# A change to a kernel

A Trainium2 kernel in raw Bass. Each change is traced through the code before it is run; then its result is given, and at the end why.

## The inputs

From the reference program:

~~~python
kernel_name = 'mk_vit_tower_postln_d1_tok_img256_r4_4946d8'
~~~

The reference program's inputs, by name, type and shape:

~~~text
x: float32 [32, 64, 64, 1]
L0_tok_p_w: float32 [3, 32]
L0_tok_p_b: float32 [32]
L0_tok_fw1: float32 [4, 32, 32, 12, 12, 2]
L0_tok_fw2: float32 [4, 32, 32, 12, 12, 2]
L0_tok_w_w: float32 [4, 32, 32]
L0_tok_w_b: float32 [4, 32]
L0_tok_bn_g: float32 [4, 32]
L0_tok_bn_b: float32 [4, 32]
L0_tok_q_w: float32 [32, 1]
L0_tok_q_b: float32 [1]
L0_attn_Wq: float32 [4, 64, 64]
L0_attn_Wk: float32 [4, 64, 64]
L0_attn_Wv: float32 [4, 64, 64]
L0_attn_Wo: float32 [4, 64, 64]
L0_attn_bo: float32 [4, 64]
L0_attn_ln1_g: float32 [4, 64]
L0_attn_ln1_b: float32 [4, 64]
L0_attn_W1: float32 [4, 64, 256]
L0_attn_b1: float32 [4, 256]
L0_attn_W2: float32 [4, 256, 64]
L0_attn_b2: float32 [4, 64]
L0_attn_ln2_g: float32 [4, 64]
L0_attn_ln2_b: float32 [4, 64]
L0_ffn_sW1: float32 [64, 64]
L0_ffn_sb1: float32 [64]
L0_ffn_sW2: float32 [64, 128]
L0_ffn_sb2: float32 [128]
L0_ffn_sW3: float32 [128, 64]
L0_ffn_sb3: float32 [64]
L0_ffn_eW1: float32 [4, 64, 128]
L0_ffn_eb1: float32 [4, 128]
L0_ffn_eW2: float32 [4, 128, 64]
L0_ffn_eb2: float32 [4, 64]
L0_ffn_eW3: float32 [4, 64, 64]
L0_ffn_eb3: float32 [4, 64]
L0_ffn_gW: float32 [64, 4]
L0_ffn_gb: float32 [4]
~~~

## The kernel

This version passes the check below. Parts that the changes do not touch are left out, as marked.

~~~python
import numpy as np
import concourse.bass as bass
from concourse import mybir
from contextlib import ExitStack
LAYERS = 4
BATCH = 32
S = 64
CH = 32
MODES = 12
Q = 32
P = 128
PAIRS = BATCH // 2
# ... lines 13 to 16 left out
N_TURN = 128 + 128
# ... lines 18 to 33 left out
    for part, s in ((0, 1.0), (1, -1.0)):
# ... lines 35 to 40 left out
    for part in range(2):
        twice[:, part, :, part] = 2.0
    gather = np.zeros((2, 2, CH, MODES // 2, Q))
    for par in range(2):
        for part in range(2):
# ... lines 46 to 97 left out
        for par in range(2):
# ... lines 99 to 122 left out
    one = np.ones(S)
    grid_spec = np.zeros((MODES, 3, 2, 2, Q))
    for f, (fx, fy) in enumerate(((lines, one), (one, lines), (one, one))):
        both = np.einsum("jk,m->mjk", wave_x @ fx, wave_y @ fy)
# ... lines 127 to 159 left out
    for f, row in enumerate((p_w[1], p_w[2], p_b)):
# ... lines 161 to 166 left out
def token_room(room, q, b2):
    at = N_TURN + 256 * q
    return room[S * b2:S * (b2 + 1), at:at + 256].rearrange("p (t y) -> p t y", y=S)
def tower_kernel(nc, pixels, turned, weights, lift_rows, modes, table, grid, grid_spectra, tower_out):
# ... lines 171 to 173 left out
    X_AXIS = mybir.AxisListType.X
# ... lines 175 to 191 left out
    with ExitStack() as ctx:
        def sb(name, shape):
            return ctx.enter_context(nc.sbuf_tensor(name, shape, f32))
        def sem(name):
            return ctx.enter_context(nc.semaphore(name))
        V = sb("V", [P, 16 * BATCH * S])
        MZ = sb("MZ", [P, MODES * 512])
# ... lines 199 to 225 left out
        G = [A[:, 2048 * i:2048 * (i + 1)] for i in range(4)]
# ... lines 227 to 234 left out
        def bank(i, n=1):
            return ps[:, 512 * i:512 * (i + n)]
# ... lines 237 to 252 left out
        s_mask = sem("s_mask")
# ... lines 254 to 372 left out
        def _(act):
            act.wait_ge(s_lift, 3)
            nc.scalar.copy(l_spec, bank(1)[:, 0:3 * P]).then_inc(s_lspec, 1)
            scale, bias = small[:, 0:1], small[:, 1:2]
            def relu(n):
                for k in range(0, 16, 8 if n < 2 else 16):
                    pair = Vk[:, k:k + 8 if n < 2 else 16, P * n:P * (n + 1)]
                    nc.scalar.activation(pair, pair, ACT.Relu, bias=bias, scale=scale).then_inc(s_relu_half if n < 2 and k == 0 else s_relu, 1)
            def squares(i):
                act.wait_ge(s_conv, i + 1)
                two = bank(6 if i < PIECES else 4 * (i % 2), 2)
                nc.scalar.activation(two, two, ACT.Square, bias=small[:, 18:19], accum_out=acc[:, i:i + 1]).then_inc(s_csq, 1)
            for l in range(L):
# ... lines 386 to 391 left out
                for q in range(OCT):
                    for r in range(4):
                        for h in range(2):
                            act.wait_ge(s_U, 2 * (UNITS * l + 4 * q + r) + h + 1)
                            nc.scalar.activation(Vm[:, 2 * h:2 * h + 2, r, 512 * q:512 * (q + 1)],
                                                 bank(half_of_u(q, r) + 2 * h, 2).rearrange("p (m n) -> p m n", m=2),
                                                 ACT.Identity, bias=w_bias[l]).then_inc(s_V, 1)
                act.wait_ge(s_bn, 2 * l + 2)
                nc.scalar.activation(small[:, 10:11], small[:, 3:4], ACT.Sqrt, bias=small[:, 23:24]).then_inc(s_sqrt, 1)
# ... lines 401 to 419 left out
            nc.scalar.copy(flat, bank(4)[:, 0:256]).then_inc(s_stepa, 1)
            act.wait_ge(s_pbias, 1)
            for i in range(0, UNITS, 2):
                act.wait_ge(s_proj, i + 1)
                nc.scalar.activation(A[:, 512 * i:512 * (i + 1)], bank(i % 4), ACT.Identity,
                                     bias=small[:, 14:15], scale=1.0).then_inc(s_ua, 1)
# ... lines 426 to 434 left out
        def _(dve):
            chain = [0]
            def link(ins):
                chain[0] += 1
                ins.then_inc(s_chain, 1)
                dve.wait_ge(s_chain, chain[0])
# ... lines 441 to 454 left out
            for l in range(L):
# ... lines 456 to 469 left out
                def spectra_x(u):
                    dve.wait_ge(s_fx, PAIRS * (l - 1) + 2 * u + 2)
                    src = bank(4 if l == L - 1 else 4 + 2 * (u % 2), 2).rearrange("p (i n) -> p i n", i=2)[:, :, 0:MODES * CH]
                    dst = MZ[:, :].rearrange("p (k i s) -> p i k s", i=PAIRS, s=Q)[:, 2 * u:2 * u + 2]
                    nc.vector.transpose(dst, src.rearrange("p i (c k) -> p i k c", c=CH)).then_inc(s_S, 1)
# ... lines 475 to 492 left out
                for k in range(KYP):
                    dve.wait_ge(s_mix, KYP * l + k + 1)
                    src = bank(2 * (k % 4), 2).rearrange("p (h j b) -> p b h j", h=2, b=BATCH)
                    dst = MZ[:, 1024 * k:1024 * (k + 1)].rearrange("p (b h j) -> p b h j", h=2, j=16)
                    nc.vector.transpose(dst, src).then_inc(s_Z, 1)
# ... lines 498 to 549 left out
                nc.vector.scalar_tensor_tensor(out=small[:, 1:2], in0=small[:, 0:1], scalar=small[:, 5:6], in1=bn_bias[l],
                                               op0=ALU.mult, op1=ALU.add).then_inc(s_norm, 1)
                dve.wait_ge(s_norm, l + 1)
            dve.wait_ge(s_work, 32)
            nc.vector.tensor_tensor(conv_2.rearrange("p (a c) -> p a c", a=2), twice.rearrange("p (a c) -> p a c", a=2),
                                    conv_w[L - 1].unsqueeze(1).broadcast_to([P, 2, CH]), ALU.mult).then_inc(s_twice, 1)
# ... lines 556 to 595 left out
            nc.vector.reduce_sum(acc[:, 49:50], acc[:, 0:47], X_AXIS).then_inc(s_bn, 1)
# ... lines 597 to 603 left out
            nc.vector.scalar_tensor_tensor(out=small[:, 9:10], in0=small[:, 5:6], scalar=-0.25, in1=small[:, 8:9],
                                           op0=ALU.mult, op1=ALU.add).then_inc(s_bn, 1)
# ... lines 606 to 619 left out
            nc.vector.tensor_tensor(m_proj[:, :], pick, bank(1)[:, 0:1].broadcast_to([P, Q]), ALU.mult).then_inc(s_mproj, 1)
# ... lines 621 to 624 left out
            nc.vector.scalar_tensor_tensor(out=small[:, 16:17], in0=small[:, 15:16], scalar=w_bias[l], in1=small[:, 12:13],
                                           op0=ALU.mult, op1=ALU.add).then_inc(s_gain, 1)
            dve.wait_ge(s_pb, 1)
            nc.vector.tensor_scalar(small[:, 14:15], bank(2)[:, 0:1], q_bias, None, ALU.add).then_inc(s_pbias, 1)
            dve.wait_ge(s_pbias, 1)
            for i in range(1, UNITS, 2):
                dve.wait_ge(s_proj, i + 1)
                nc.vector.tensor_scalar(A[:, 512 * i:512 * (i + 1)], bank(i % 4), small[:, 14:15], None, ALU.add).then_inc(s_uv, 1)
# ... lines 633 to 641 left out
        def _(pe):
# ... lines 643 to 654 left out
            for g in range(3):
                for ri in range(2):
                    at = Q * (MODES * ri + 4 * g)
# ... lines 658 to 674 left out
            for l in range(L):
# ... lines 676 to 712 left out
                def convolve(unit, quadrants, banks):
                    q, r = unit // 4, unit % 4
                    for j in range(4):
                        for n, i in enumerate(quadrants):
                            rows = slice(Q * i, Q * (i + 1))
                            last = nc.tensor.matmul(bank(banks + n)[Q * j:Q * (j + 1), :], conv_w[l][rows, :],
                                                    Vm[rows, j, r, 512 * q:512 * (q + 1)], start=True, stop=True,
                                                    tile_position=(Q * i, Q * j))
# ... lines 721 to 770 left out
                for k in range(KYP):
# ... lines 772 to 783 left out
                    for kx in range(MODES):
                        for par in range(2):
                            for kxh in range(2):
# ... lines 787 to 790 left out
                                last = nc.tensor.matmul(out.rearrange("p (i b) -> p i b", b=2),
                                                        W[ky][rows, kx, :], src, start=True, stop=True,
                                                        tile_position=(64 * kxh, 64 * par))
# ... lines 794 to 800 left out
                def inverse_x(quad):
                    base = half_of_x(quad)
                    for k in range(KYP):
                        if quad == 0:
                            pe.wait_ge(s_Z, KYP * l + max(k + 1, 4))
                        for par in range(2):
                            rows = slice(64 * par, 64 * (par + 1))
                            at = 512 * (base + 2 * par) + P * k
# ... lines 809 to 811 left out
                def unit(q, r):
                    base = half_of_u(q, r)
                    def inverse_y(step):
                        for quad in range(2):
                            for h in range(2):
# ... lines 817 to 819 left out
                                at = 512 * (base + i) + 256 * quad + P * h
                                last = nc.tensor.matmul(ps[:, at:at + P], G[(2 * q + quad) % 4][rows, x:x + P], inv_y[rows, :],
                                                        start=step < 2 and quad == 0, stop=step >= 2 and quad == 1,
                                                        tile_position=(64 * h, 0))
# ... lines 824 to 826 left out
                    for half in range(2):
                        for j in range(4):
                            for i in range(4):
# ... lines 830 to 834 left out
                                nc.tensor.matmul(out, kernel, src.rearrange("p (s h n) -> p h s n", s=2, h=2)[:, half],
                                                 start=False, stop=False,
                                                 tile_position=(Q * i, Q * j))
# ... lines 838 to 885 left out
            for i in range(UNITS):
# ... lines 887 to 898 left out
                if i == 8:
                    pe.wait_ge(s_stepa, 2)
                    pe.wait_ge(s_stepv, 1)
                    for part in range(2):
                        for b in range(4):
                            rows, cols = slice(Q * b, Q * b + 2 * MODES), slice(64 * (b % 2), 64 * (b % 2) + 64)
                            last = nc.tensor.matmul(bank(4 + b // 2)[cols, :].rearrange("p (g y) -> p g y", y=S),
                                                    last_x[rows, S * part:S * (part + 1)],
                                                    half_way[rows, :].rearrange("p (g a y) -> p a g y", a=2, y=S)[:, part],
                                                    start=part == 0, stop=part == 1, tile_position=(Q * b, 64 * (b % 2)))
# ... lines 909 to 915 left out
DEPTH = 4
EMB = 64
HEADS = 8
DH = EMB // HEADS
FF = 4 * EMB
TILES = BATCH * S // P
GROUPS = 4
GT = TILES // GROUPS
GP = GT // 2
GH = GT * HEADS
# ... lines 926 to 933 stand in the diff
    out = np.zeros((DEPTH, P, W_LAYER), np.float32)
# ... lines 935 to 945 stand in the diff
            for i, v in enumerate((ln1_g, ln1_b, ln2_g, ln2_b)):
                out[l, rows, W_LN + i] = v[l]
        for c in range(2):
            out[l, :, W_2 + EMB * c:W_2 + EMB * (c + 1)] = W2[l, P * c:P * (c + 1)]
            out[l, :, W_B1 + c] = b1[l, P * c:P * (c + 1)]
    return out
def mixture_layout(sW1, sb1, sW2, sb2, sW3, sb3, eW1, eb1, eW2, eb2, eW3, eb3, gW, gb):
    out = np.zeros((P, E_ALL), np.float32)
    for par in range(2):
        rows = slice(EMB * par, EMB * (par + 1))
# ... lines 956 to 965 left out
    for e in range(EXPERTS):
        out[:, E_2 + EMB * e:E_2 + EMB * (e + 1)] = eW2[e]
        out[:, E_B1 + e] = eb1[e]
        for t in range(TILES):
            at = E_B3 + EMB * (t % 8)
            out[EXPERTS * t + e, at:at + EMB] = eb3[e]
    out[:, E_S3:E_S3 + EMB] = sW3
    out[:, E_SB2] = sb2
# ... lines 974 to 980 stand in the diff
                          axis=1).astype(np.float32)
def token_kernel(nc, tower_out, layers, mixture, table, out):
    f32 = mybir.dt.float32
    ALU = mybir.AluOpType
    ACT = mybir.ActivationFunctionType
    X_AXIS = mybir.AxisListType.X
    SCALE = DH ** -0.25
    G = GROUPS
    NX = TILES * EMB
    spec, room, s_stored, s_u = (KEPT[k] for k in ("spec", "room", "s_out", "s_tokens"))
    with ExitStack() as ctx:
        def sb(name, shape):
            return ctx.enter_context(nc.sbuf_tensor(name, shape, f32))
        def sem(name):
            return ctx.enter_context(nc.semaphore(name))
        u0T = sb("u0T", [P, NX])
        xT = sb("xT", [P, NX])
        sqT = sb("sqT", [P, NX])
        h0T = sb("h0T", [P, NX])
        hT = sb("hT", [P, NX])
        qs = sb("qs", [P, NX])
        qe = sb("qe", [P, NX])
        ks = sb("ks", [P, NX])
# ... lines 1004 to 1010 stand in the diff
        wsum = sb("wsum", [P, DEPTH, 4])
        bcol = sb("bcol", [P, 2 * DEPTH + 1])
        wm = sb("wm", [P, E_ALL])
        cst = sb("cst", [P, 3 * P + 2 + EXPERTS])
        dev = sb("dev", [P, TILES])
        rdev = sb("rdev", [P, TILES])
        tiny = sb("tiny", [P, 2 + 4 * DEPTH + 3])
        st = sb("st", [P, 12, TILES])
        hst = sb("hst", [P, 4, TILES * HEADS])
        kst = sb("kst", [P, 4, TILES])
        gates = sb("gates", [P, 9, TILES * EXPERTS])
        ps = ctx.enter_context(nc.psum_tensor("tps", [P, 4096], f32))
        zT, zsq, nrm, coT, zb = qs, qe, ke, vs, ks
        ident, own, centre = (cst[:, P * i:P * (i + 1)] for i in range(3))
        mean, prefer = cst[:, 3 * P:3 * P + 2], cst[:, 3 * P + 2:3 * P + 2 + EXPERTS]
        turn, in_order, u0 = room[:, 0:P], room[:, P:2 * P], room[:, N_TURN:N_TURN + NX]
        def bank(g, i, at=0, n=GW):
# ... lines 1028 to 1033 stand in the diff
        s_wm = sem("s_wm")
        s_cst = sem("s_cst")
        s_link = sem("s_link")
        s_utr = sem("s_utr")
        s_uraw = sem("s_uraw")
# ... lines 1039 to 1043 left out
        s_sq = sem("s_sq")
        s_var = sem("s_var")
        s_ln = sem("s_ln")
        s_r = sem("s_r")
        s_rb = sem("s_rb")
        s_tiny = sem("s_tiny")
        s_h0 = sem("s_h0")
# ... lines 1051 to 1057 stand in the diff
        s_vs = sem("s_vs")
        s_krec = sem("s_krec")
        s_qrec = sem("s_qrec")
        s_qn = sem("s_qn")
        s_ktr = sem("s_ktr")
        s_qtr = sem("s_qtr")
        s_kqT = sem("s_kqT")
        s_ctx = sem("s_ctx")
        s_cx = sem("s_cx")
        s_out = sem("s_attn")
        s_oT = sem("s_oT")
        s_wo = sem("s_wo")
# ... lines 1070 to 1111 left out
        HALF = NX // 2
        def mbank(i, n=HALF):
            return ps[:, 512 * (i % 8):512 * (i % 8) + n]
        def hidden_1(i):
            e = (i // 2) % 4
            bias = wm[:, E_B1 + e:E_B1 + e + 1] if i < 16 else wm[:, E_SB1:E_SB1 + 1]
            return h1[:, HALF * i:HALF * (i + 1)], bias
        def hidden_2(i):
            ep = (i // 2) % 2
            bias = wm[:, E_SB2:E_SB2 + 1] if 4 <= i < 8 else wm[:, E_B2 + ep:E_B2 + ep + 1]
            return h2[:, HALF * i:HALF * (i + 1)], bias
# ... lines 1123 to 1129 left out
        def _(sp):
# ... lines 1131 to 1134 left out
            for l in range(1, DEPTH):
                sp.dma_start(wl[:, l, :], layers[l]).then_inc(s_wl[l], 16)
            sp.dma_start(wm[:, :], mixture).then_inc(s_wm, 16)
            for h in range(2):
                sp.wait_ge(s_nrm, h + 1)
                sp.dma_start(out[BATCH // 2 * h:BATCH // 2 * (h + 1)].rearrange("(t b) x y -> (b x) t y", b=2),
                             nrm[:, HALF * h:HALF * (h + 1)].rearrange("p (t y) -> p t y", y=S)).then_inc(s_done, 16)
# ... lines 1142 to 1147 stand in the diff
                    for g in range(G):
                        pool.wait_ge(s_h0, (2 * l + which) * G + g + 1)
                        gain, bias = (wl[:, l, W_LN + 2 * which + i:W_LN + 2 * which + i + 1] for i in range(2))
                        nc.gpsimd.tensor_scalar(part(hT, g), part(h0T, g), gain, bias, ALU.mult, ALU.add).then_inc(s_h, 1)
                    if which == 0:
                        for g in range(G):
                            pool.wait_ge(s_qrec, l * G + g + 1)
                            heads = [P, GH, DH]
                            nc.gpsimd.tensor_tensor(part(qs, g).rearrange("p (h d) -> p h d", d=DH),
# ... lines 1157 to 1162 stand in the diff
        @block.scalar
        def _(act):
            nc.scalar.dma_start(cst[:, :], table).then_inc(s_cst, 16)
            nc.scalar.dma_start(wl[:, 0, :], layers[0]).then_inc(s_wl[0], 16)
            for g in range(G):
                act.wait_ge(s_utr, g + 1)
                nc.scalar.copy(part(h0T, g), bank(g, 0)).then_inc(s_uraw, 1)
            act.wait_ge(s_tiny, 1)
            def deviation(n, ready, done):
                for g in range(G):
                    act.wait_ge(ready, n * G + g + 1)
                    nc.scalar.activation(dev[:, GT * g:GT * (g + 1)], bank(g, 0, 0, GT), ACT.Sqrt,
                                         bias=tiny[:, 0:1]).then_inc(done, 1)
# ... lines 1176 to 1186 left out
                    nc.scalar.activation(part(sqT, g), part(xT if n else u0T, g), ACT.Square).then_inc(s_sq, 1)
            for l in range(DEPTH):
                preload(ACT.Sqrt)
                square(l, 0)
                deviation(2 * l, s_var, s_ln)
                preload(ACT.Exp)
# ... lines 1193 to 1209 stand in the diff
                    nc.scalar.copy(part(oT, g), bank(g, 0)).then_inc(s_oT, 1)
                square(l, 1)
                deviation(2 * l + 1, s_var, s_ln)
                preload(ACT.Gelu)
                for g in range(G):
                    act.wait_ge(s_ff, l * G + g + 1)
                    for c in range(2):
                        nc.scalar.activation(part(gl, g, 4)[:, 2 * GW * c:2 * GW * (c + 1)].rearrange("p (a n) -> p a n", a=2),
                                             bank(g, 0, 0, 1024).rearrange("p (a n) -> p a n", a=2)[:, :, GW * c:GW * (c + 1)],
                                             ACT.Gelu, bias=wl[:, l, W_B1 + c:W_B1 + c + 1]).then_inc(s_gl, 1)
            preload(ACT.Sqrt)
            for g in range(G):
                act.wait_ge(s_x, (2 * DEPTH - 1) * G + g + 1)
                nc.scalar.activation(part(sqT, g), part(xT, g), ACT.Square).then_inc(s_zsq, 1)
            deviation(0, s_zvar, s_zdev)
            preload(ACT.Exp)
            act.wait_ge(s_glog, 1)
            nc.scalar.activation(gates[:, 1, :], gates[:, 0, :], ACT.Exp).then_inc(s_gexp, 1)
            act.wait_ge(s_wm, 16)
            for i in range(18):
                if i == 5:
                    act.wait_ge(s_top, 1)
                    nc.scalar.activation(st[:, 8, :], st[:, 7, :], ACT.Exp).then_inc(s_texp, 1)
                if i not in first_v:
                    act.wait_ge(s_m1, i + 1)
                    dst, bias = hidden_1(i)
                    nc.scalar.activation(dst, mbank(M1 + i), ACT.Relu, bias=bias).then_inc(s_m1a, 1)
            act.wait_ge(s_ctr, 1)
            nc.scalar.copy(coT[:, 0:P], mbank(MT, P)).then_inc(s_coT, 1)
            for i in range(12):
                if i not in second_v:
                    act.wait_ge(s_m2, i + 1)
                    dst, bias = hidden_2(i)
                    nc.scalar.activation(dst, mbank(M2[i]), ACT.Relu, bias=bias).then_inc(s_m2a, 1)
# ... lines 1244 to 1247 left out
            for h in range(2):
                act.wait_ge(s_evar, h + 1)
                nc.scalar.activation(dev[:, 8 * h:8 * (h + 1)], mbank(MV + 3 * h, 8), ACT.Sqrt,
                                     bias=tiny[:, 0:1]).then_inc(s_edev, 1)
        @block.vector
        def _(dve):
            chain = [0]
            def link(ins):
                chain[0] += 1
                ins.then_inc(s_link, 1)
                dve.wait_ge(s_link, chain[0])
            dve.wait_ge(s_cst, 16)
            nc.vector.memset(tiny[:, 0:1], EPS).then_inc(s_tiny, 1)
            for g in range(G):
                dve.wait_ge(s_ucen, g + 1)
# ... lines 1263 to 1274 stand in the diff
                for g in range(G):
                    n = 2 * l + which
                    dve.wait_ge(s_ln, n * G + g + 1)
                    nc.vector.reciprocal(rdev[:, GT * g:GT * (g + 1)], dev[:, GT * g:GT * (g + 1)]).then_inc(s_r, 1)
                for g in range(G):
                    dve.wait_ge(s_rb, n * G + g + 1)
                    nc.vector.tensor_tensor(part(h0T, g), part(xT if n else u0T, g), bank(g, 0), ALU.mult).then_inc(s_h0, 1)
            def residual(l, which, done, b):
                for g in range(G):
                    dve.wait_ge(done, l * G + g + 1)
                    last_one = l == DEPTH - 1 and which
                    if last_one:
                        dve.wait_ge(s_zb, g + 1)
                    nc.vector.scalar_tensor_tensor(out=part(xT, g), in0=bank(g, b), scalar=bcol[:, 2 * l + which:2 * l + which + 1],
                                                   in1=part(zb if last_one else xT if l or which else u0T, g),
                                                   op0=ALU.add, op1=ALU.add).then_inc(s_x, 1)
            def centre_mixture():
                dve.wait_ge(s_wm, 16)
                third = [(wm[:, at:at + EMB * n].rearrange("p (n c) -> p n c", c=EMB), n) for at, n in ((E_3, 2), (E_S3, 1), (E_B3, 8))]
                for i, (w, n) in enumerate(third):
                    total = st[:, i, 0:n]
                    link(nc.vector.reduce_sum(total, w, X_AXIS))
                    nc.vector.scalar_tensor_tensor(out=w, in0=total.unsqueeze(2).broadcast_to([P, n, EMB]), scalar=-1.0 / EMB,
                                                   in1=w, op0=ALU.mult, op1=ALU.add).then_inc(s_scen, 1)
            for l in range(DEPTH):
                scaled(l, 0)
                if l == 0:
# ... lines 1302 to 1315 stand in the diff
                    hsum, hrec = hst[:, 1, GH * g:GH * (g + 1)], hst[:, 2, GH * g:GH * (g + 1)]
                    link(nc.vector.reduce_sum(hsum, q3, X_AXIS))
                    nc.vector.reciprocal(hrec, hsum).then_inc(s_qrec, 1)
                for g in range(G):
                    dve.wait_ge(s_ke, l * G + g + 1)
                    ksum, krec = kst[:, 1, GT * g:GT * (g + 1)], kst[:, 2, GT * g:GT * (g + 1)]
                    link(nc.vector.reduce_sum(ksum, part(ke, g).rearrange("p (i n) -> p i n", n=S), X_AXIS))
# ... lines 1323 to 1335 stand in the diff
                residual(l, 0, s_wo, 1)
                scaled(l, 1)
                if l + 1 < DEPTH:
                    centre_layer(l + 1)
                if l == 0:
                    centre_mixture()
                residual(l, 1, s_ff2, 0)
            for g in range(G):
                dve.wait_ge(s_zdev, g + 1)
                nc.vector.reciprocal(rdev[:, GT * g:GT * (g + 1)], dev[:, GT * g:GT * (g + 1)]).then_inc(s_zr, 1)
            for g in range(G):
                dve.wait_ge(s_zrb, g + 1)
                dve.wait_ge(s_x, (2 * DEPTH - 1) * G + g + 1)
                nc.vector.tensor_tensor(part(hT, g), part(xT, g), bank(g, 0), ALU.mult).then_inc(s_nT, 1)
# ... lines 1350 to 1354 left out
            def spread(i):
                return st[:, i, :].unsqueeze(2).broadcast_to(te)
            dve.wait_ge(s_sb3, 1)
            nc.vector.tensor_copy(bcol[:, 2 * DEPTH:2 * DEPTH + 1], mbank(5, 1)).then_inc(s_sb3, 1)
            link(nc.vector.tensor_tensor(gate(2), mbank(7, TILES * EXPERTS).rearrange("p (t e) -> p t e", e=EXPERTS),
                                         wm[:, E_GB:E_GB + EXPERTS].unsqueeze(1).broadcast_to(te), ALU.add))
            link(nc.vector.reduce_max(st[:, 9, :], gate(2), X_AXIS))
            nc.vector.tensor_tensor(gate(0), gate(2), spread(9), ALU.subtract).then_inc(s_glog, 1)
# ... lines 1363 to 1376 left out
            nc.vector.tensor_tensor(st[:, 7, :], st[:, 10, :], st[:, 9, :], ALU.subtract).then_inc(s_top, 1)
# ... lines 1378 to 1385 left out
            for i in first_v:
                dve.wait_ge(s_m1, i + 1)
                dst, bias = hidden_1(i)
                nc.vector.tensor_scalar(dst, mbank(M1 + i), bias, 0.0, ALU.add, ALU.max).then_inc(s_m1v, 1)
            for half in range(2):
                for n in range(4):
                    i = 8 * half + n
                    dve.wait_ge(s_cs, 2 * half + n // 2 + 1)
                    dve.wait_ge(s_m2a, taken(second_v, i + 1)[1])
                    dst, _ = hidden_2(i)
                    nc.vector.tensor_tensor(dst, dst, mbank(MC[4 * half + n]), ALU.mult).then_inc(s_hs, 1)
                if half == 0:
                    for i in second_v:
                        dve.wait_ge(s_m2, i + 1)
                        dst, bias = hidden_2(i)
                        nc.vector.tensor_scalar(dst, mbank(M2[i]), bias, 0.0, ALU.add, ALU.max).then_inc(s_m2v, 1)
            dve.wait_ge(s_sb3, 2)
            for h in range(2):
                dve.wait_ge(s_m3, h + 1)
                nc.vector.scalar_tensor_tensor(out=zT[:, HALF * h:HALF * (h + 1)], in0=mbank(M3 + h), scalar=bcol[:, 2 * DEPTH:2 * DEPTH + 1],
                                               in1=hT[:, HALF * h:HALF * (h + 1)], op0=ALU.add, op1=ALU.add).then_inc(s_zT, 1)
            for h in range(2):
# ... lines 1408 to 1410 left out
                nc.vector.tensor_tensor(nrm[:, HALF * h:HALF * (h + 1)].rearrange("p (t e) -> p t e", e=EMB),
                                        mbank(MO + h).rearrange("p (t e) -> p t e", e=EMB),
                                        rdev[:, 8 * h:8 * (h + 1)].unsqueeze(2).broadcast_to([P, 8, EMB]), ALU.mult).then_inc(s_nrm, 1)
        @block.tensor
        def _(pe):
# ... lines 1416 to 1428 left out
            def token_variance(g):
                for t in range(GP):
                    last = nc.tensor.matmul(bank(g, 0, 2 * t, 2), part(sqT, g)[:, P * t:P * (t + 1)], mean, start=True, stop=True)
                return last
            def spread_over_features(g):
                for t in range(GP):
                    for par in range(2):
                        r = rdev[:, GT * g + 2 * t + par:GT * g + 2 * t + par + 1].broadcast_to([P, EMB])
                        last = nc.tensor.matmul(bank(g, 0, P * t, P)[EMB * par:EMB * (par + 1), :], r, ident, start=True, stop=True)
# ... lines 1438 to 1445 left out
                    spread_over_features(g).then_inc(s_rb, 1)
            for l in range(DEPTH):
                w = wl[:, l, :]
                variance(l, 0)
                pe.wait_ge(s_wl[l], 16)
                for g in range(G):
# ... lines 1452 to 1491 stand in the diff
                for g in range(G):
# ... lines 1493 to 1507 stand in the diff
                    pe.wait_ge(s_gl, 2 * (l * G + g + 1))
                    for c in range(2):
                        for par in range(2):
                            last = nc.tensor.matmul(bank(g, 0)[EMB * par:EMB * (par + 1), :], w[:, W_2 + EMB * c:W_2 + EMB * (c + 1)],
                                                    part(gl, g, 4)[:, GW * (2 * c + par):GW * (2 * c + par + 1)],
# ... lines 1513 to 1528 left out
            def freed(at):
                was = at - 8
# ... lines 1531 to 1538 left out
            def first_layer(i):
# ... lines 1540 to 1544 left out
                if i < 16:
                    half, e, par = i // 8, (i // 2) % 4, i % 2
# ... lines 1547 to 1564 left out
            nc.tensor.transpose(mbank(MT, P), gates[:, 7:9, :].rearrange("p a n -> p (a n)"), ident).then_inc(s_ctr, 1)
            def second_layer(i):
                half, ep, par = i // 8, (i // 2) % 2, i % 2
# ... lines 1568 to 1575 left out
            def shared_second(i):
                half, par = (i - 4) // 2, i % 2
# ... lines 1578 to 1580 left out
                nc.tensor.matmul(mbank(M2[i]), wm[rows, E_S2:E_S2 + P], h1[rows, HALF * (16 + half):HALF * (17 + half)],
                                 start=True, stop=True, tile_position=(EMB * par, 0)).then_inc(s_m2, 1)
            def tile_of(half, par, n):
                return 8 * half + 2 * n + par
            def spread_gates(half):
                for ep in range(2):
                    for par in range(2):
                        freed(MC[4 * half + 2 * ep + par])
                    for n in range(4):
                        for par in range(2):
                            at = EMB * par + Q * half
# ... lines 1592 to 1609 left out
            for half in range(2):
                freed(M3 + half)
                pe.wait_ge(s_hs, 4 * (half + 1))
                dst = [mbank(M3 + half)[EMB * par:EMB * (par + 1), :] for par in range(2)]
                for ep in range(2):
                    for par in range(2):
                        at = HALF * (8 * half + 2 * ep + par)
                        nc.tensor.matmul(dst[par], wm[:, E_3 + EMB * ep:E_3 + EMB * (ep + 1)], h2[:, at:at + HALF], start=ep == 0, stop=False)
                for par in range(2):
                    at = HALF * (4 + 2 * half + par)
                    nc.tensor.matmul(dst[par], wm[:, E_S3:E_S3 + EMB], h2[:, at:at + HALF], start=False, stop=False)
                rows = slice(Q * half, Q * (half + 1))
                for n in range(4):
                    for par in range(2):
                        at = E_B3 + EMB * (tile_of(half, par, n) % 8)
# ... lines 1625 to 1666 left out
~~~

## The check

Each version is built for the chip and then run in the instruction-level simulator with its race detector on. The run must end, and the outputs must be finite and agree with the reference within bounds. A version can fail by a data race, a semaphore race, a deadlock, NaN or inf, wrong values, a read of memory that it has not written, or a refusal by the build. The simulator fills memory that was never written with NaN and refuses most reads of bytes that still belong to an earlier tile. The race detector takes semaphore waits and drains, with what follows from them, as order. Queue order serves between TensorE's matmuls and transposes, except in the row-tile case below; on another engine it does not order a compute instruction's write after an earlier compute instruction's read, whatever the distance. It also counts as data races, when nothing orders them, two engines on one PSUM bank and 32-partition quadrant, reads included; two matmuls from different row tiles of one tiling mode into one bank and quadrant; and two Pool instructions in which different Q7 cores both read or both write the same 16 partitions, the cores being counted from each operand's start partition. A wait on an engine's compute instruction covers its earlier compute instructions. Most reads of SBUF or PSUM bytes last written under another tensor's name are refused, padding included.

## Change 1, to the kernel above

~~~diff
--- before.py
+++ after.py
@@ -926,8 +926,8 @@
 GW = GT * EMB
 EXPERTS = 4
 HID = 128
-W_QV, W_K, W_O, W_1, W_2 = 0, 256, 384, 512, 768
-W_LN, W_B1, W_BO, W_LAYER = 896, 900, 902, 904
+W_QV, W_K, W_O, W_1, W_2 = 0, 128, 192, 256, 512
+W_LN, W_B1, W_BO, W_LAYER = 640, 644, 646, 648
 E_1, E_2, E_3, E_S1, E_S2, E_S3 = 0, 512, 768, 896, 1024, 1152
 E_G, E_B1, E_B2, E_SB1, E_SB2, E_GB, E_B3, E_SB3, E_ALL = 1216, 1224, 1228, 1230, 1231, 1232, 1236, 1748, 1749
 def token_layout(Wq, Wk, Wv, Wo, bo, ln1_g, ln1_b, W1, b1, W2, b2, ln2_g, ln2_b):
@@ -935,11 +935,10 @@
     for l in range(DEPTH):
         for par in range(2):
             rows = slice(EMB * par, EMB * (par + 1))
-            cols = EMB * par
-            out[l, rows, W_QV + cols:W_QV + cols + EMB] = Wq[l]
-            out[l, rows, W_QV + P + cols:W_QV + P + cols + EMB] = Wv[l]
-            out[l, rows, W_K + cols:W_K + cols + EMB] = Wk[l]
-            out[l, rows, W_O + cols:W_O + cols + EMB] = Wo[l]
+            out[l, rows, W_QV:W_QV + EMB] = Wq[l]
+            out[l, rows, W_QV + EMB:W_QV + 2 * EMB] = Wv[l]
+            out[l, rows, W_K:W_K + EMB] = Wk[l]
+            out[l, rows, W_O:W_O + EMB] = Wo[l]
             out[l, rows, W_1:W_1 + FF] = W1[l]
             out[l, rows, W_BO] = bo[l]
             out[l, rows, W_BO + 1] = b2[l]
@@ -974,7 +973,7 @@
     out[:, E_GB:E_GB + EXPERTS] = gb
     return out
 def token_constants():
-    own = np.kron(np.eye(2 * HEADS), np.ones((DH, DH)))
+    own = np.tile(np.kron(np.eye(HEADS), np.ones((DH, DH))), (2, 2))
     mean = np.kron(np.eye(2), np.full((EMB, 1), 1.0 / EMB))
     prefer = np.tile(np.arange(EXPERTS, 0.0, -1.0), (P, 1))
     return np.concatenate([np.eye(P), own, np.eye(P) - np.kron(np.eye(2), np.full((EMB, EMB), 1.0 / EMB)), mean, prefer],
@@ -1004,7 +1003,8 @@
         ke = sb("ke", [P, NX])
         kqT = sb("kqT", [P, GROUPS, 2, GW])
         vs = sb("vs", [P, NX])
-        cx = sb("cx", [P, 2 * NX])
+        cx = sb("cx", [P, NX])
+        mask = sb("mask", [P, NX])
         oT = sb("oT", [P, NX])
         gl = sb("gl", [P, 4 * NX])
         wl = sb("wl", [P, DEPTH, W_LAYER])
@@ -1028,6 +1028,8 @@
             return ps[:, 512 * (2 * g + i) + at:512 * (2 * g + i) + at + n]
         def part(a, g, k=1):
             return a[:, k * GW * g:k * GW * (g + 1)]
+        def queries_values(g, i):
+            return bank(g, 0, 0, 512).rearrange("p (a w f) -> p a w f", w=2, f=EMB)[:, :, i]
         def stat(i, g):
             return st[:, i, GT * g:GT * (g + 1)]
         s_wl = [sem(f"s_wl{l}") for l in range(DEPTH)]
@@ -1051,7 +1053,9 @@
         s_h = sem("s_h")
         s_q = sem("s_q")
         s_kv = sem("s_kv")
-        s_kmax = sem("s_kmax")
+        s_kmin = sem("s_kmin")
+        s_wk = sem("s_wk")
+        s_mask = sem("s_mask")
         s_qs = sem("s_qs")
         s_ke = sem("s_ke")
         s_qe = sem("s_qe")
@@ -1142,6 +1146,19 @@
             sp.wait_ge(s_done, 32)
         @block.gpsimd
         def _(pool):
+            def scale_keys(l):
+                pool.wait_ge(s_wl[l], 16)
+                keys = wl[:, l, W_K:W_K + EMB]
+                nc.gpsimd.tensor_scalar(keys, keys, -SCALE, 0.0, ALU.mult, ALU.add).then_inc(s_wk, 1)
+            def own_over_sums(l, g):
+                pool.wait_ge(s_krec, l * G + g + 1)
+                if l:
+                    pool.wait_ge(s_cx, (l - 1) * G + g + 1)
+                each = [P, GT, EMB]
+                nc.gpsimd.tensor_tensor(part(mask, g).rearrange("p (i e) -> p i e", e=EMB),
+                                        own[:, 0:EMB].unsqueeze(1).broadcast_to(each),
+                                        kst[:, 2, GT * g:GT * (g + 1)].unsqueeze(2).broadcast_to(each), ALU.mult).then_inc(s_mask, 1)
+            scale_keys(0)
             for l in range(DEPTH):
                 for which in range(2):
                     pool.wait_ge(s_wl[l], 16)
@@ -1157,6 +1174,10 @@
                                                     part(qe, g).rearrange("p (h d) -> p h d", d=DH),
                                                     hst[:, 2, GH * g:GH * (g + 1)].unsqueeze(2).broadcast_to(heads),
                                                     ALU.mult).then_inc(s_qn, 1)
+                        for g in range(G):
+                            own_over_sums(l, g)
+                        if l + 1 < DEPTH:
+                            scale_keys(l + 1)
             for g in range(G):
                 pool.wait_ge(s_x, (2 * DEPTH - 2) * G + g + 1)
                 nc.gpsimd.tensor_tensor(part(zb, g), part(xT, g), part(u0T, g), ALU.add).then_inc(s_zb, 1)
@@ -1193,17 +1214,17 @@
                 for g in range(G):
                     act.wait_ge(s_qs, l * G + g + 1)
                     nc.scalar.activation(part(qe, g), part(qs, g), ACT.Exp, scale=SCALE).then_inc(s_qe, 1)
-                    act.wait_ge(s_kmax, l * G + g + 1)
+                    act.wait_ge(s_kmin, l * G + g + 1)
                     for i in range(GT):
                         last = nc.scalar.activation(part(ke, g)[:, S * i:S * (i + 1)], bank(g, 1, S * i, S), ACT.Exp,
-                                                    bias=kst[:, 3, GT * g + i:GT * g + i + 1], scale=SCALE)
+                                                    bias=kst[:, 0, GT * g + i:GT * g + i + 1], scale=-1.0)
                     last.then_inc(s_ke, 1)
                 for g in range(G):
-                    nc.scalar.copy(part(vs, g), bank(g, 1, GW)).then_inc(s_vs, 1)
+                    nc.scalar.copy(part(vs, g).rearrange("p (a f) -> p a f", f=EMB), queries_values(g, 1)).then_inc(s_vs, 1)
                 for g in range(G):
                     act.wait_ge(s_ktr, l * G + g + 1)
                     act.wait_ge(s_qtr, l * G + g + 1)
-                    nc.scalar.copy(kqT[:, g].rearrange("p a n -> p (a n)"), bank(g, 0, 0, 2 * GW)).then_inc(s_kqT, 1)
+                    nc.scalar.copy(kqT[:, g].rearrange("p a n -> p (a n)"), bank(g, 1, 0, 2 * GW)).then_inc(s_kqT, 1)
                 preload(ACT.Sqrt)
                 for g in range(G):
                     act.wait_ge(s_out, l * G + g + 1)
@@ -1263,12 +1284,11 @@
                 nc.vector.tensor_copy(part(u0T, g), bank(g, 1)).then_inc(s_u0T, 1)
             def centre_layer(l):
                 dve.wait_ge(s_wl[l], 16)
-                wo = wl[:, l, W_O:W_O + P].rearrange("p (a e) -> p a e", e=EMB)
-                w2 = wl[:, l, W_2:W_2 + P].rearrange("p (a e) -> p a e", e=EMB)
-                for i, w in enumerate((wo, w2)):
-                    total = wsum[:, l, 2 * i:2 * i + 2]
+                for at, n in ((W_O, 1), (W_2, 2)):
+                    w = wl[:, l, at:at + EMB * n].rearrange("p (a e) -> p a e", e=EMB)
+                    total = wsum[:, l, n - 1:2 * n - 1]
                     link(nc.vector.reduce_sum(total, w, X_AXIS))
-                    last = nc.vector.scalar_tensor_tensor(out=w, in0=total.unsqueeze(2).broadcast_to([P, 2, EMB]), scalar=-1.0 / EMB,
+                    last = nc.vector.scalar_tensor_tensor(out=w, in0=total.unsqueeze(2).broadcast_to([P, n, EMB]), scalar=-1.0 / EMB,
                                                           in1=w, op0=ALU.mult, op1=ALU.add)
                     last.then_inc(s_wcen, 1)
             def scaled(l, which):
@@ -1302,14 +1322,14 @@
                     centre_layer(0)
                 for g in range(G):
                     dve.wait_ge(s_q, l * G + g + 1)
-                    hmax, kmax, kshift = hst[:, 0, GH * g:GH * (g + 1)], kst[:, 0, GT * g:GT * (g + 1)], kst[:, 3, GT * g:GT * (g + 1)]
-                    q3 = bank(g, 0, GW).rearrange("p (h d) -> p h d", d=DH)
-                    link(nc.vector.reduce_max(hmax, q3, X_AXIS))
-                    nc.vector.tensor_tensor(part(qs, g).rearrange("p (h d) -> p h d", d=DH), q3,
-                                            hmax.unsqueeze(2).broadcast_to([P, GH, DH]), ALU.subtract).then_inc(s_qs, 1)
+                    hmax, kmin = hst[:, 0, GH * g:GH * (g + 1)], kst[:, 0, GT * g:GT * (g + 1)]
+                    q4 = queries_values(g, 0).rearrange("p a (h d) -> p a h d", d=DH)
+                    most = hmax.rearrange("p (a h) -> p a h", h=HEADS)
+                    link(nc.vector.reduce_max(most, q4, X_AXIS))
+                    nc.vector.tensor_tensor(part(qs, g).rearrange("p (a h d) -> p a h d", h=HEADS, d=DH), q4,
+                                            most.unsqueeze(3).broadcast_to([P, GT, HEADS, DH]), ALU.subtract).then_inc(s_qs, 1)
                     dve.wait_ge(s_kv, l * G + g + 1)
-                    link(nc.vector.reduce_max(kmax, bank(g, 1).rearrange("p (i n) -> p i n", n=S), X_AXIS))
-                    nc.vector.tensor_scalar(kshift, kmax, -SCALE, None, ALU.mult).then_inc(s_kmax, 1)
+                    nc.vector.tensor_reduce(kmin, bank(g, 1).rearrange("p (i n) -> p i n", n=S), X_AXIS, ALU.min).then_inc(s_kmin, 1)
                 for g in range(G):
                     dve.wait_ge(s_qe, l * G + g + 1)
                     q3 = part(qe, g).rearrange("p (h d) -> p h d", d=DH)
@@ -1323,13 +1343,11 @@
                     nc.vector.reciprocal(krec, ksum).then_inc(s_krec, 1)
                 for g in range(G):
                     dve.wait_ge(s_ctx, l * G + g + 1)
-                    dve.wait_ge(s_krec, l * G + g + 1)
-                    for t in range(GP):
-                        for b in range(2):
-                            i = GT * g + 2 * t + b
-                            last = nc.vector.scalar_tensor_tensor(out=cx[:, P * i:P * (i + 1)], in0=bank(g, b, P * t, P),
-                                                                  scalar=kst[:, 2, i:i + 1], in1=own, op0=ALU.mult, op1=ALU.mult)
-                    last.then_inc(s_cx, 1)
+                    dve.wait_ge(s_mask, l * G + g + 1)
+                    found = bank(g, 0, 0, 1024).rearrange("p (b n) -> p b n", b=2)[:, :, 0:GP * EMB]
+                    nc.vector.tensor_tensor(part(cx, g).rearrange("p (t b e) -> p t b e", b=2, e=EMB),
+                                            found.rearrange("p b (t e) -> p t b e", e=EMB),
+                                            part(mask, g).rearrange("p (t b e) -> p t b e", b=2, e=EMB), ALU.mult).then_inc(s_cx, 1)
                 dve.wait_ge(s_bcol, l + 1)
                 nc.vector.tensor_copy(bcol[:, 2 * l:2 * l + 2], bank(3, 1, 0, 2)).then_inc(s_bc, 1)
                 dve.wait_ge(s_bc, l + 1)
@@ -1452,40 +1470,52 @@
                     pe.wait_ge(s_h, 2 * l * G + g + 1)
                     h = part(hT, g)
                     for t in range(GP):
-                        last = nc.tensor.matmul(bank(g, 0, GW)[:, P * t:P * (t + 1)], h[:, P * t:P * (t + 1)],
-                                                w[:, W_QV:W_QV + P], start=True, stop=True)
+                        for par in range(2):
+                            rows = slice(EMB * par, EMB * (par + 1))
+                            last = nc.tensor.matmul(bank(g, 0, P * (2 * t + par), P), h[rows, P * t:P * (t + 1)],
+                                                    w[rows, W_QV:W_QV + P], start=True, stop=True, tile_position=(EMB * par, 0))
                     last.then_inc(s_q, 1)
-                    nc.tensor.matmul(bank(g, 1), w[:, W_K:W_K + P], h, start=True, stop=True)
+                    pe.wait_ge(s_wk, l + 1)
+                    for par in range(2):
+                        rows = slice(EMB * par, EMB * (par + 1))
+                        last = nc.tensor.matmul(bank(g, 1)[rows, :], w[rows, W_K:W_K + EMB], h[rows, :], start=True, stop=True,
+                                                tile_position=(EMB * par, EMB * par))
+                    last.then_inc(s_kv, 1)
+                for g in range(G):
+                    pe.wait_ge(s_ke, l * G + g + 1)
                     for t in range(GP):
-                        last = nc.tensor.matmul(bank(g, 1, GW)[:, P * t:P * (t + 1)], h[:, P * t:P * (t + 1)],
-                                                w[:, W_QV + P:W_QV + 2 * P], start=True, stop=True)
-                    last.then_inc(s_kv, 1)
-                for g in range(G):
-                    pe.wait_ge(s_ke, l * G + g + 1)
-                    pe.wait_ge(s_qs, l * G + g + 1)
-                    for t in range(GP):
-                        last = nc.tensor.transpose(bank(g, 0, P * t, P), part(ke, g)[:, P * t:P * (t + 1)], ident)
+                        last = nc.tensor.transpose(bank(g, 1, P * t, P), part(ke, g)[:, P * t:P * (t + 1)], ident)
                     last.then_inc(s_ktr, 1)
-                for g in range(G):
+                def turn_queries(g):
                     pe.wait_ge(s_qn, l * G + g + 1)
                     for t in range(GP):
-                        last = nc.tensor.transpose(bank(g, 0, GW + P * t, P), part(qs, g)[:, P * t:P * (t + 1)], ident)
+                        last = nc.tensor.transpose(bank(g, 1, GW + P * t, P), part(qs, g)[:, P * t:P * (t + 1)], ident)
                     last.then_inc(s_qtr, 1)
-                for g in range(G):
+                def contexts(g):
                     pe.wait_ge(s_kqT, l * G + g + 1)
                     pe.wait_ge(s_vs, l * G + g + 1)
                     for t in range(GP):
-                        for b in range(2):
-                            rows = slice(S * b, S * (b + 1))
-                            last = nc.tensor.matmul(bank(g, b, P * t, P), kqT[rows, g, 0, P * t:P * (t + 1)],
-                                                    part(vs, g)[rows, P * t:P * (t + 1)], start=True, stop=True,
-                                                    tile_position=(S * b, 0))
+                        for par in range(2):
+                            for b in range(2):
+                                rows, at = slice(S * b, S * (b + 1)), P * t + EMB * par
+                                last = nc.tensor.matmul(bank(g, b, EMB * t, EMB)[EMB * par:EMB * (par + 1), :],
+                                                        kqT[rows, g, 0, at:at + EMB], part(vs, g)[rows, at:at + EMB],
+                                                        start=True, stop=True, tile_position=(S * b, EMB * par))
                     last.then_inc(s_ctx, 1)
+                for g in range(G - 1):
+                    turn_queries(g)
+                contexts(0)
+                turn_queries(G - 1)
+                for g in range(1, G):
+                    contexts(g)
                 for g in range(G):
                     pe.wait_ge(s_cx, l * G + g + 1)
                     for i in range(GT):
-                        last = nc.tensor.matmul(bank(g, 0, S * i, S), part(cx, g, 2)[:, P * i:P * (i + 1)],
-                                                kqT[:, g, 1, S * i:S * (i + 1)], start=True, stop=True)
+                        for par in range(2):
+                            rows = slice(EMB * par, EMB * (par + 1))
+                            last = nc.tensor.matmul(bank(g, 0, S * i, S)[rows, :], part(cx, g)[rows, EMB * i:EMB * (i + 1)],
+                                                    kqT[rows, g, 1, S * i:S * (i + 1)], start=True, stop=True,
+                                                    tile_position=(EMB * par, EMB * par))
                     last.then_inc(s_out, 1)
                 nc.tensor.matmul(bank(3, 1, 0, 2), centre, w[:, W_BO:W_BO + 2], start=True, stop=True).then_inc(s_bcol, 1)
                 pe.wait_ge(s_wcen, 2 * l + 1)
@@ -1493,15 +1523,19 @@
                     pe.wait_ge(s_oT, l * G + g + 1)
                     if g == G - 1:
                         pe.wait_ge(s_bc, l + 1)
-                    nc.tensor.matmul(bank(g, 1), w[:, W_O:W_O + P], part(oT, g), start=True, stop=True).then_inc(s_wo, 1)
+                    for par in range(2):
+                        rows = slice(EMB * par, EMB * (par + 1))
+                        last = nc.tensor.matmul(bank(g, 1)[rows, :], w[rows, W_O:W_O + EMB], part(oT, g)[rows, :],
+                                                start=True, stop=True, tile_position=(EMB * par, EMB * par))
+                    last.then_inc(s_wo, 1)
                 variance(l, 1)
                 for g in range(G):
                     pe.wait_ge(s_h, (2 * l + 1) * G + g + 1)
                     for c in range(2):
-                        for par in range(2):
-                            rows = slice(EMB * par, EMB * (par + 1))
-                            last = nc.tensor.matmul(bank(g, par, GW * c), w[rows, W_1 + P * c:W_1 + P * (c + 1)],
-                                                    part(hT, g)[rows, :], start=True, stop=True, tile_position=(EMB * par, 0))
+                        for par, half in ((0, 0), (1, 1), (0, 1), (1, 0)):
+                            rows, at = slice(EMB * par, EMB * (par + 1)), W_1 + P * c + EMB * half
+                            last = nc.tensor.matmul(bank(g, par, GW * c)[EMB * half:EMB * (half + 1), :], w[rows, at:at + EMB],
+                                                    part(hT, g)[rows, :], start=True, stop=True, tile_position=(EMB * par, EMB * half))
                     last.then_inc(s_ff, 1)
                 pe.wait_ge(s_wcen, 2 * l + 2)
                 for g in range(G):
~~~

### Trace

1. The hunks in order.
   - W_* offsets: W_QV=0, W_K=128, W_O=192, W_1=256, W_2=512, W_LAYER=648. The weights lose their zero off-diagonal blocks.
   - token_layout: Wq, Wv, Wk, Wo stacked per parity on rows 0-63 and 64-127.
   - token_constants: `own` becomes a tiled 64x64 mask.
   - Buffers: cx halves to NX, `mask` [P, NX] is new.
   - queries_values: a view of bank(g, 0).
   - Semaphores: s_kmax goes; s_kmin, s_wk, s_mask arrive.
   - Pool: scale_keys and own_over_sums.
   - ACT: ke with bias kst[:, 0], scale -1; vs from bank(g, 0); kqT from bank(g, 1).
   - DVE: centre_layer sizes, q4 reductions, a min reduction, one product for cx.
   - PE: q/v, k, contexts, attention output, Wo and W1 all with 64-row tiles; the transposes write to bank(g, 1).

2. Constants: TILES = 32*64/128 = 16, GT = 4, GP = 2, GW = 256, GH = 32. Weight spans: QV 0..127, K 128..191, O 192..255, W_1 256..511, W_2 512..639, LN 640..643, B1 644..645, BO 646..647. They tile 648 columns with no overlap. SBUF: cx loses NX columns and mask takes NX, while wl shrinks, so space does not grow.

3. Do the new key sign and shift agree? scale_keys makes Wk := -SCALE*Wk, so bank(g, 1) holds y = -SCALE*k. kmin = min y = -SCALE*max k. `bias=kst[:, 0, ...], scale=-1.0` gives exp(SCALE*k - SCALE*max k), the former value. The values close.

4. scale_keys(0) waits `s_wl[0]` and increments s_wk to 1; PE waits `s_wk, l + 1` = 1 before the first k matmul. scale_keys(l + 1) is issued on Pool after own_over_sums(l, 3), and the increments come in layer order. It writes wl[:, l+1, 128:192], while centre_layer(l+1) on DVE writes 192..255 and 512..639: disjoint bytes. No race there.

5. own_over_sums(0, g) waits s_krec = g+1. That increment follows `reciprocal(krec, ksum)` on DVE, which has waited s_cst, so `own` is loaded. For l > 0 it also waits s_cx, so DVE has finished reading the old mask. DVE waits s_mask before cx, which replaces the removed s_krec wait. The next layer's krec write on DVE comes after that s_mask wait, so the Pool read of kst[:, 2] is over. This hand-off is ordered both ways.

6. centre_layer: (W_O, 1) uses wsum[:, l, 0:1]; (W_2, 2) uses wsum[:, l, 1:3]; w is [P, 1, 64] and [P, 2, 64]. s_wcen still rises twice a layer, matching `2 * l + 1` and `2 * l + 2`.

7. The first PE hunk, by hand for l=0, g=0. The loop is `for t in range(GP): for par in range(2):` with output `bank(g, 0, P * (2 * t + par), P)`.
   - t=0, par=0: rows 0..63 of h and w, tile_position=(0, 0), output bank 0 columns 0..127, partitions 0..127 (128 stationary columns).
   - t=0, par=1: rows 64..127, tile_position=(64, 0), output bank 0 columns 128..255, partitions 0..127.
   - t=1, par=0: tile (0, 0), columns 256..383.
   - t=1, par=1: tile (64, 0), columns 384..511.

   bank(g, 0, at, n) is ps[:, 512*(2g)+at : ...], and `at` reaches 384 with n=128, so all four lie within one 512-word bank.

8. Are the par=0 and par=1 matmuls ordered? Both are 64-row by 128-column tiles, hence one tiling mode, and they sit in different row tiles. They write the same bank on all four quadrants. Disjoint columns do not help: the Trainium skill's PSUM page states that two TensorE writes from different row tiles of one tiling mode into one bank and quadrant raise the collision, and leaves it to software to order them. The only waits are `pe.wait_ge(s_h, 2 * l * G + g + 1)` before the loop and `pe.wait_ge(s_wk, l + 1)` after it; nothing stands between the two. `last.then_inc(s_q, 1)` is attached only after the fourth, and PE does not wait on it inside the loop. Queue order between TensorE instructions does not serve across row tiles under the check. The pair is an unordered PSUM conflict, on every group and every layer: bank 2 at g=1, bank 6 at g=3, again at l=3.

9. Do the other new row-tiled matmuls have the same shape?
   - k: par writes `bank(g, 1)[rows, :]`, rows 0..63 or 64..127, so the quadrants are apart.
   - contexts: row tile b writes `bank(g, b, ...)`, a bank per row tile.
   - Attention output and Wo: row tile par writes `[rows, :]`, quadrants apart.
   - W_1: row tile par writes bank(g, par), in any of the orders (0,0), (1,1), (0,1), (1,0).

   Each of these gives a row tile its own bank or its own quadrants. The q/v loop alone does not. The removed code used K=128 rows there with no row tiles.

10. Remaining PSUM traffic. DVE reads q from bank(g, 0) through s_qs; ACT reads v from the same bank only after its loop waited s_qs for every g, so the two do not meet. ke transposes into bank(g, 1) wait s_ke, which follows s_kmin, so the key readers are done. turn_queries waits s_qn and lands in columns 256..511 of bank(g, 1). The kqT copy waits s_ktr and s_qtr. contexts waits s_kqT and s_vs before overwriting both banks. These close.

11. Does the reordered PE stream deadlock? turn_queries(0..2) need s_qn, from Pool after s_qrec; contexts(0) needs kqT(0) and all of vs(0); both come from ACT without needing turn_queries(3). contexts needs nothing of the mask. DVE's cx(0) waits s_ctx and s_mask, and Pool reaches own_over_sums after its four qn products, which depend only on s_qrec. No cycle.

12. Shapes at cx: found is [P, 2, 512] cut to 128 columns, viewed as [P, 2(t), 2(b), 64]; cx and mask parts are 256 = 2*2*64. One PSUM input only, legal on VectorE. contexts writes bank(g, b) at columns 64*t, t = 0..1, on both partition halves, so every element read has been written. queries_values views 512 as a=4, w=2, f=64, with a = 2t+par, matching step 7.

13. Weighing: arithmetic, shapes, slots and the semaphore waits traced above close. The q/v matmuls with tile positions (0, 0) and (64, 0), back to back into one bank and all quadrants, stay unordered on every schedule, and are met at the first group of layer 0. The forecast is a data race as a PSUM bank conflict between row tiles.

Verdict before the run: it fails with a data race (chance of passing: 4 in 100).

### Result

The version failed with a data race.

~~~text
PsumBankConflict: PSUM bank conflict (core 0): PE WRITE(tps) and the earlier PE WRITE(tps) both use PSUM bank 0, partitions 0-31, and nothing orders them: the earlier instruction is PE instruction #5301 and engine PE is only synchronized with PE instructions through #5288. PSUM collision: two Tensor Engine matmuls from different row tiles (stationary operands at SBUF partitions 0 and 64, tiling mode 64x128) write the same PSUM bank quadrant (partitions 0-127 and 0-127) without ordering. The PE array runs different row tiles of one tiling mode concurrently; on trn2 this is NRT error 1004 (PSUM_COLLISION) at 4 or more fp32 columns per matmul and silently wrong sums at 1-2 columns.
Prior Instruction I-8619 :  PE Matmult wait:S[s_h]>=1 out=[dt.float32@tps_set:[[4096, 128], [1, 128]]] in=[dt.float32@wl_set:[[2592, 64], [1, 128]], dt.float32@hT_set:[[1024, 64], [1, 128]]] start_tensor_calc=True stop_tensor_calc=True tile_size=(64, 128) tile_position=(0, 0) 
Current Instruction I-8620 :  PE Matmult out=[dt.float32@tps_set+128:[[4096, 128], [1, 128]]] in=[dt.float32@wl_set+165888:[[2592, 64], [1, 128]], dt.float32@hT_set+65536:[[1024, 64], [1, 128]]] start_tensor_calc=True stop_tensor_calc=True tile_size=(64, 128) tile_position=(64, 0) 
~~~

## Trying a fix

Step 8 found this. Matmuls I-8619 at `tile_position=(0, 0)` and I-8620 at (64, 0), both in mode 64x128, write `tps` bank 0; the earlier one is #5301, and PE is only synchronized through #5288. The repair tried here makes row tile 64 wait for row tile 0's completion.

~~~diff
--- before.py
+++ after.py
@@ -1054,4 +1054,5 @@
         s_q = sem("s_q")
         s_kv = sem("s_kv")
+        s_q_top = sem("s_q_top")
         s_kmin = sem("s_kmin")
         s_wk = sem("s_wk")
@@ -1470,7 +1471,10 @@
                     pe.wait_ge(s_h, 2 * l * G + g + 1)
                     h = part(hT, g)
-                    for t in range(GP):
-                        for par in range(2):
-                            rows = slice(EMB * par, EMB * (par + 1))
+                    for par in range(2):
+                        rows = slice(EMB * par, EMB * (par + 1))
+                        if par:
+                            last.then_inc(s_q_top, 1)
+                            pe.wait_ge(s_q_top, l * G + g + 1)
+                        for t in range(GP):
                             last = nc.tensor.matmul(bank(g, 0, P * (2 * t + par), P), h[rows, P * t:P * (t + 1)],
                                                     w[rows, W_QV:W_QV + P], start=True, stop=True, tile_position=(EMB * par, 0))
~~~

With `par` outermost, both matmuls of row tile 0 finish before `s_q_top` reaches `l * G + g + 1`, and only then does row tile 64 write the bank. One increment per group keeps the count exact over 16 groups, and the increment precedes its wait, so no deadlock arises. Columns and readers stay the same. The risks are one more semaphore and a second fault later in the layer that the first one hid; neither looks likely. Chance of passing: 85 in 100.

The patched version stopped with an error in the simulator.

~~~text
RuntimeError: Attempt to update semaphore #177 s_sb3 but uncleared and last updated by s_uv
~~~

### A second try, on top of the first

The first try's cause stands: the PSUM conflict no longer stops the run. Its patch fell short, because the semaphore it added brings a new fault. The message says that #177, now `s_sb3`, is updated uncleared after the tower's `s_uv`. One more declaration before `s_sb3` likely moved it onto a number that nothing clears; the allocator and the clearing are not printed. Change 1 itself had turned `s_kmax` into `s_kmin`, `s_wk` and `s_mask`, two more, so dropping `s_q_top` alone may not be enough. The repair tried here returns to the passing version's count and numbering. `s_q` can carry both halves of a group, two increments each. `s_wk` is redundant: Pool issues `scale_keys(l)` before the `s_h` increment that PE awaits. The mask products can count on `s_qn`, whose increments are all Pool's, in program order.

~~~diff
--- before.py
+++ after.py
@@ -1054,8 +1054,5 @@
         s_q = sem("s_q")
         s_kv = sem("s_kv")
-        s_q_top = sem("s_q_top")
         s_kmin = sem("s_kmin")
-        s_wk = sem("s_wk")
-        s_mask = sem("s_mask")
         s_qs = sem("s_qs")
         s_ke = sem("s_ke")
@@ -1151,5 +1148,5 @@
                 pool.wait_ge(s_wl[l], 16)
                 keys = wl[:, l, W_K:W_K + EMB]
-                nc.gpsimd.tensor_scalar(keys, keys, -SCALE, 0.0, ALU.mult, ALU.add).then_inc(s_wk, 1)
+                nc.gpsimd.tensor_scalar(keys, keys, -SCALE, 0.0, ALU.mult, ALU.add)
             def own_over_sums(l, g):
                 pool.wait_ge(s_krec, l * G + g + 1)
@@ -1159,5 +1156,5 @@
                 nc.gpsimd.tensor_tensor(part(mask, g).rearrange("p (i e) -> p i e", e=EMB),
                                         own[:, 0:EMB].unsqueeze(1).broadcast_to(each),
-                                        kst[:, 2, GT * g:GT * (g + 1)].unsqueeze(2).broadcast_to(each), ALU.mult).then_inc(s_mask, 1)
+                                        kst[:, 2, GT * g:GT * (g + 1)].unsqueeze(2).broadcast_to(each), ALU.mult).then_inc(s_qn, 1)
             scale_keys(0)
             for l in range(DEPTH):
@@ -1323,5 +1320,5 @@
                     centre_layer(0)
                 for g in range(G):
-                    dve.wait_ge(s_q, l * G + g + 1)
+                    dve.wait_ge(s_q, 2 * (l * G + g + 1))
                     hmax, kmin = hst[:, 0, GH * g:GH * (g + 1)], kst[:, 0, GT * g:GT * (g + 1)]
                     q4 = queries_values(g, 0).rearrange("p a (h d) -> p a h d", d=DH)
@@ -1345,5 +1342,5 @@
                 for g in range(G):
                     dve.wait_ge(s_ctx, l * G + g + 1)
-                    dve.wait_ge(s_mask, l * G + g + 1)
+                    dve.wait_ge(s_qn, (2 * l + 1) * G + g + 1)
                     found = bank(g, 0, 0, 1024).rearrange("p (b n) -> p b n", b=2)[:, :, 0:GP * EMB]
                     nc.vector.tensor_tensor(part(cx, g).rearrange("p (t b e) -> p t b e", b=2, e=EMB),
@@ -1474,11 +1471,10 @@
                         rows = slice(EMB * par, EMB * (par + 1))
                         if par:
-                            last.then_inc(s_q_top, 1)
-                            pe.wait_ge(s_q_top, l * G + g + 1)
+                            last.then_inc(s_q, 1)
+                            pe.wait_ge(s_q, 2 * (l * G + g) + 1)
                         for t in range(GP):
                             last = nc.tensor.matmul(bank(g, 0, P * (2 * t + par), P), h[rows, P * t:P * (t + 1)],
                                                     w[rows, W_QV:W_QV + P], start=True, stop=True, tile_position=(EMB * par, 0))
                     last.then_inc(s_q, 1)
-                    pe.wait_ge(s_wk, l + 1)
                     for par in range(2):
                         rows = slice(EMB * par, EMB * (par + 1))
@@ -1492,5 +1488,5 @@
                     last.then_inc(s_ktr, 1)
                 def turn_queries(g):
-                    pe.wait_ge(s_qn, l * G + g + 1)
+                    pe.wait_ge(s_qn, 2 * l * G + g + 1)
                     for t in range(GP):
                         last = nc.tensor.transpose(bank(g, 1, GW + P * t, P), part(qs, g)[:, P * t:P * (t + 1)], ident)
~~~

The declarations are again as many as in the passing version, with `s_kmin` in the place of `s_kmax`, so `s_sb3` should return to its old number. Per layer `s_q` rises by 8, two per group, and `s_qn` by 8, four products and then four masks, as the patched waits count. The risks are a left-out wait on `s_q` or `s_qn` with the old counts, and a fault in the mixture part that no run has reached yet. Chance of passing: 86 in 100.

The patched version passed the check.

The pass confirms that the added wait orders the two row tiles and that the semaphore error is gone; the patched version was not run on a chip. The patch cures the fault, but row tile 64 now waits for row tile 0 in each group, so their overlap in the query/value loop is given up. The renumbering is a guess at left-out lines, and no run tested the merged `s_q`, `s_qn` or dropped `s_wk` alone.

## Why change 1 failed

The deciding rule is in the message and in the Trainium skill's PSUM page: matmuls from different row tiles of one tiling mode must not write one bank and quadrant unordered. Before the change, the query and value matmuls each used all 128 rows, so they had no row tiles and queue order served.

The first try showed a second rule: the simulator refuses to update a semaphore number that is uncleared and was last updated under another name. Going back to the passing version's number of semaphores removed that error; which declaration had brought it about was not shown.

A chip would be harmed by the first fault: the PSUM page measured error 1004 at four or more fp32 columns, and here there are 128.

The trace in hindsight. Steps 7 and 8 decided it. Step 9 rightly clears the other row-tiled loops. The first run settled the race but stopped there; the pass of the patched version bears out the closures of steps 10 and 11, though with its own waits in the query/value loop and for the mask. The trace did not weigh the number of semaphores declared, which the first try's run brought up. The race rested on no left-out lines; the cause of the semaphore error does, since the allocation and the clearing are not printed.

To carry over. When a full-row matmul is split into row tiles, check for each pair of row tiles of one mode that they write different PSUM banks or different 32-partition quadrants, or that a wait for the earlier one's completion or an explicit drain lies between them; disjoint columns and TensorE queue order do not serve. Where a second kernel takes over semaphore numbers, count the declarations too.
